# A change to a kernel

A Trainium2 kernel in raw Bass. Each change is traced through the code before it is run; then its result is given, and at the end why.

## The inputs

From the reference program:

~~~python
kernel_name = 'mk_adj_preln_d1_adj_r2_39692c'
_drawn_inputs = setup_inputs
def setup_inputs(seed: int=0):
    np.random.seed(seed)
    _w = jnp.asarray
    def _rec_inputs():
        import jax
        import jax.numpy as jnp
        _gk = jax.random.key(seed)
        x = -0.001547 + 1.001 * jax.random.normal(jax.random.fold_in(_gk, 1), (64, 128, 128), jnp.float32)
        _w = (1.0 + jnp.arange(128, dtype=jnp.float32)) ** (-0.5)
        _w = _w / _w.mean()
        _pij = jnp.clip(0.125 * _w[:, None] * _w[None, :], 0.0, 1.0)
        _a = jax.random.uniform(jax.random.fold_in(_gk, 2), (64, 128, 128)) < _pij
        _a = jnp.logical_or(_a, jnp.swapaxes(_a, -1, -2))
        _a = jnp.logical_or(_a, jnp.eye(128, dtype=bool))
        _af = _a.astype(jnp.float32)
        _af = _af * jax.random.uniform(jax.random.fold_in(_gk, 3), (64, 128, 128), jnp.float32, 0.05, 4.99997)
        adj = _af
        return (x, adj)
    x, adj = _rec_inputs()
    def _L0_gnn_setup():
        import jax, jax.numpy as jnp
        import numpy as np
        B, N, NAB, NF, NG = (8, 128, 128, 128, 64)
        CUTOFF = 5.0
        LN2 = float(np.log(2.0))
        def ssp(x):
            return jax.nn.softplus(x) - LN2
        key = jax.random.key(seed)
        ks = jax.random.split(key, 12)
        r = jax.random.normal(ks[0], (B, N, NAB), dtype=jnp.float32)
        e = jax.random.uniform(ks[1], (B, N, N), dtype=jnp.float32) * CUTOFF
        A = (jax.random.uniform(ks[2], (B, N, N)) < 0.3).astype(jnp.float32)
        s = 0.05
        W1 = jax.random.normal(ks[3], (NF, NG), dtype=jnp.float32) * s
        b1 = jnp.zeros((NF,), jnp.float32)
        W2 = jax.random.normal(ks[4], (NF, NF), dtype=jnp.float32) * s
        b2 = jnp.zeros((NF,), jnp.float32)
        Wa = jax.random.normal(ks[5], (NF, NAB), dtype=jnp.float32) * s
        Wd1 = jax.random.normal(ks[6], (NAB, NF), dtype=jnp.float32) * s
        bd1 = jnp.zeros((NAB,), jnp.float32)
        Wd2 = jax.random.normal(ks[7], (NAB, NAB), dtype=jnp.float32) * s
        bd2 = jnp.zeros((NAB,), jnp.float32)
        return {'r': r, 'e': e, 'A': A, 'W1': W1, 'b1': b1, 'W2': W2, 'b2': b2, 'Wa': Wa, 'Wd1': Wd1, 'bd1': bd1, 'Wd2': Wd2, 'bd2': bd2}
    _L0_gnn_all = _L0_gnn_setup()
    _L0_gnn_in = {k: v for k, v in _L0_gnn_all.items() if k in ('W1', 'b1', 'W2', 'b2', 'Wa', 'Wd1', 'bd1', 'Wd2', 'bd2')}
    del _L0_gnn_all
    return {'x': x, 'adj': adj, 'L0_gnn_W1': _L0_gnn_in['W1'], 'L0_gnn_b1': _L0_gnn_in['b1'], 'L0_gnn_W2': _L0_gnn_in['W2'], 'L0_gnn_b2': _L0_gnn_in['b2'], 'L0_gnn_Wa': _L0_gnn_in['Wa'], 'L0_gnn_Wd1': _L0_gnn_in['Wd1'], 'L0_gnn_bd1': _L0_gnn_in['bd1'], 'L0_gnn_Wd2': _L0_gnn_in['Wd2'], 'L0_gnn_bd2': _L0_gnn_in['bd2']}
def setup_inputs(seed=0):
    import zlib
    import numpy as np
    out = dict(_drawn_inputs(seed))
    spreads = {'L0_gnn_b1': (0.0, 0.1),
     'L0_gnn_b2': (0.0, 0.1),
     'L0_gnn_bd1': (0.0, 0.346),
     'L0_gnn_bd2': (0.0, 0.1)}
    factors = {}
    for name, (base, spread) in spreads.items():
        noise = np.random.default_rng([zlib.crc32(name.encode()), seed]).standard_normal(out[name].shape)
        drawn = base * np.exp(spread * noise) if base else spread * noise
        out[name] = jnp.asarray(drawn.astype(out[name].dtype))
    for name, factor in factors.items():
        out[name] = (out[name] * factor).astype(out[name].dtype)
    return out
~~~

## The kernel

This version passes the check below. Lines that stand in the diff are not repeated here, as marked.

~~~python
import numpy as np
import concourse.bass as bass
from concourse import mybir
# ... lines 4 to 18 stand in the diff
COEFF = float(np.float32(-0.5) / (WIDTH * WIDTH))
LN2 = 0.6931471805599453
# ... lines 21 to 34 stand in the diff
    fp32 = mybir.dt.float32
# ... lines 36 to 41 stand in the diff
            return ctx.enter_context(nc.sbuf_tensor(name, shape, dt))
        def ps(name, shape):
            return ctx.enter_context(nc.psum_tensor(name, shape, fp32))
        def sem(name):
            return ctx.enter_context(nc.semaphore(name))
        weights_sb = sb("weights_sb", [P, sum(COLUMNS.values())])
        def columns_of(name):
            names = list(COLUMNS)
            first = sum(COLUMNS[other] for other in names[:names.index(name)])
            return weights_sb[:, first:first + COLUMNS[name]]
        offs_col = columns_of("neg_offsets")
        b1_col, bd1_col = columns_of("b1"), columns_of("bd1")
        w1_nat = columns_of("w1")
        w1_sb = columns_of("w1_t")
        ident = columns_of("identity")
# ... lines 57 to 62 stand in the diff
        z_bound = sb("z_bound", [P, 2])
        z_most = sb("z_most", [1, 1])
# ... lines 65 to 98 stand in the diff
        own_step = sem("own_step")
# ... lines 100 to 215 stand in the diff
                dve.drain()
                nc.vector.bn_aggr(mean_var[:, :], stats[:, :]).then_inc(mean_done, 1)
                dve.wait_ge(mean_done, b + 1)
                nc.vector.tensor_scalar(var_eps[:, :], mean_var[:, 1:2], EPS, None, ALU.add).then_inc(var_ready, 1)
            def normalise(b):
# ... lines 221 to 238 stand in the diff
            def softplus_hidden(turn):
# ... lines 240 to 286 stand in the diff
                instruction.then_inc(own_step, 1)
                dve.wait_ge(own_step, steps[0])
            dve.wait_ge(batch_in, LOADS)
            norm_stats(0)
            dve.wait_ge(weights_in, WEIGHTS)
            own(nc.vector.scalar_tensor_tensor(out=w1_abs[:, :], in0=w1_nat[:, :], scalar=-1.0, in1=w1_nat[:, :],
                                               op0=ALU.mult, op1=ALU.max))
            own(nc.vector.scalar_tensor_tensor(out=z_bound[:, 1:2], in0=b1_col[:, :], scalar=-1.0, in1=b1_col[:, :],
                                               op0=ALU.mult, op1=ALU.max))
            own(nc.vector.tensor_reduce(z_bound[:, 0:1], w1_abs[:, :], AX, ALU.add))
            nc.vector.tensor_tensor(z_bound[:, 0:1], z_bound[:, 0:1], z_bound[:, 1:2], ALU.add).then_inc(bound_ready, 1)
            own(nc.vector.tensor_scalar(b1_shift[:, :], b1_col[:, :], -LN2, None, ALU.add))
            dve.wait_ge(bound_row, 1)
# ... lines 300 to 348 stand in the diff
            def ln_hidden(turn):
# ... lines 350 to 491 stand in the diff
    from concourse.bass_utils import run_bass_kernel_spmd
    distances = adj.reshape(B, GROUPS, QUARTERS, QT, 2, N).transpose(0, 2, 4, 3, 1, 5).reshape(B, QUARTERS, 2, QT, HALF)
    parts = {
        "neg_offsets": np.tile(-OFFSETS, 2).reshape(P, 1), "b1": L0_gnn_b1.reshape(P, 1), "bd1": L0_gnn_bd1.reshape(P, 1),
        "w1": L0_gnn_W1, "w1_t": np.tile(L0_gnn_W1.T, (2, 1)), "identity": np.eye(P, dtype=np.float32),
        "wa_t": L0_gnn_Wa.T, "w2_t": L0_gnn_W2.T, "wd1_t": L0_gnn_Wd1.T, "wd2_t": L0_gnn_Wd2.T,
        "b2": np.tile(L0_gnn_b2, (P, 1)), "bd2": np.tile(L0_gnn_bd2, (P, 1)),
    }
    arrays = {
        "x_t": x.transpose(1, 0, 2), "adj_t": adj.transpose(2, 0, 1), "distances": distances,
        "weights": np.concatenate([parts[name] for name in COLUMNS], axis=1),
    }
    arrays = {k: np.ascontiguousarray(v) for k, v in arrays.items()}
    nc = bacc.Bacc("TRN2", target_bir_lowering=False, num_devices=1)
    args = [nc.dram_tensor(k, v.shape, mybir.dt.from_np(v.dtype), kind="ExternalInput").ap() for k, v in arrays.items()]
    out_t = nc.dram_tensor("out_t", (P, B, F), mybir.dt.float32, kind="ExternalOutput").ap()
    gnn_kernel(nc, *args, out_t)
    got = run_bass_kernel_spmd(nc, [arrays], core_ids=[0]).results[0]["out_t"]
    return np.ascontiguousarray(got.transpose(1, 0, 2))
~~~

## The check

Each version is built for the chip and then run in the instruction-level simulator with its race detector on. The run must end, and the outputs must be finite and agree with the reference within bounds. A version can fail by a data race, a semaphore race, a deadlock, NaN or inf, wrong values, a read of memory that it has not written, or a refusal by the build. The simulator fills memory that was never written with NaN and refuses most reads of bytes that still belong to an earlier tile.

## Change 1, to the kernel above

~~~diff
--- before.py
+++ after.py
@@ -4,15 +4,16 @@
 from contextlib import ExitStack
 B, N, F, M = 64, 128, 128, 64
 P = 128
-ROWS_PER_TILE = 8
-TILES = N // ROWS_PER_TILE
 GROUPS = 4
 ROWS = N // GROUPS
 HALF = GROUPS * N
 QUARTERS = 4
-QT = TILES // QUARTERS
-SPLIT = 2
+QT = 4
+TILES = QUARTERS * QT
 PAIRS = TILES // 2
+CHUNKS = 4
+RING = 4
+R_RING = 4
 CUTOFF = 5.0
 OFFSETS = np.arange(M, dtype=np.float32) * np.float32(CUTOFF / (M - 1))
 WIDTH = OFFSETS[1] - OFFSETS[0]
@@ -21,14 +22,10 @@
 EXP_CEILING = 2.0 ** 60
 SAFE_Z = 40.0
 EPS = 1e-5
-SLOT_Y, SLOT_HIDDEN, SLOT_X, SLOT_RF, SLOT_OUT = 2, 4, 10, 12, 14
-SLOTS = [SLOT_Y, SLOT_HIDDEN, SLOT_X, SLOT_RF, SLOT_OUT]
-STEP_STATS, STEP_NORM = 5, 7
-STEP_LOADED = STEP_STATS
-QUARTER_STEPS = [6, 8, 12, 15]
-STEP_EXP, STEP_CEILING, STEP_LN, STEP_SOFTPLUS = 5, 7, 9, 11
-DIAG_STEP = ROWS + 1
-FIRST_SLOTS = 2
+SLOT_FIRST, SLOT_SECOND = 2, 5
+STEP_STATS, STEP_NORM, STEP_SQUARE_A = 0, 1, 1
+STEP_EXP, STEP_CEILING, STEP_LN, STEP_SOFTPLUS = 3, 3, 4, 4
+SLOTS = 4
 COLUMNS = {"neg_offsets": 1, "b1": 1, "bd1": 1, "w1": M, "w1_t": F, "identity": P, "wa_t": F, "w2_t": F,
            "wd1_t": F, "wd2_t": F, "b2": F, "bd2": F}
 def gnn_kernel(nc, x_t, adj_t, distances, weights, out_t):
@@ -36,6 +33,7 @@
     ALU = mybir.AluOpType
     ACT = mybir.ActivationFunctionType
     AX = mybir.AxisListType.X
+    squares = nc.dram_tensor("squares", (B, QUARTERS, 2, QT, HALF), fp32, kind="Internal").ap()
     ctx = ExitStack()
     with ctx:
         def sb(name, shape, dt=fp32):
@@ -57,6 +55,7 @@
         wa_sb, w2_sb = columns_of("wa_t"), columns_of("w2_t")
         wd1_sb, wd2_sb = columns_of("wd1_t"), columns_of("wd2_t")
         b2_all, bd2_all = columns_of("b2"), columns_of("bd2")
+        b2_col = sb("b2_col", [P, 1])
         w1_abs = sb("w1_abs", [P, M])
         b1_shift = sb("b1_shift", [P, 1])
         power_col = sb("power_col", [P, 1])
@@ -65,34 +64,38 @@
         z_safe = sb("z_safe", [1, 1], mybir.dt.int32)
         x_sb = sb("x_sb", [P, 2, F])
         adj_sb = sb("adj_sb", [P, 2, N])
-        diag = sb("diag", [P, N * DIAG_STEP])
+        adj_sq = sb("adj_sq", [P, N])
         stats = sb("stats", [P, 6])
         mean_var = sb("mean_var", [P, 2])
         var_eps = sb("var_eps", [P, 1])
         rstd = sb("rstd", [P, 1])
         xn = sb("xn", [P, F])
         xnt = sb("xnt", [P, N])
-        rf = sb("rf", [P, 2, F])
-        rf_b2 = sb("rf_b2", [P, F])
+        rft_next = sb("rft_next", [P, N])
+        rft = sb("rft", [P, N])
+        zeros = sb("zeros", [P, N])
         x_bd2 = sb("x_bd2", [P, 4, F])
-        y_sb = sb("y_sb", [P, F])
+        y_now = sb("y_now", [P, N])
         yt = sb("yt", [P, N])
         zd = sb("zd", [P, N])
         soft_d = sb("soft_d", [P, N])
         hd = sb("hd", [P, N])
         out_sb = sb("out_sb", [P, F])
-        dist_wide = sb("dist_wide", [P, QUARTERS, QT, HALF])
+        dist_wide = sb("dist_wide", [P, RING, 2, HALF])
+        sq_wide = sb("sq_wide", [P, RING, 2, 2, HALF])
         sq = sb("sq", [P, 2, 2, HALF])
-        gauss = sb("gauss", [P, 4, HALF])
-        soft = sb("soft", [P, 2, 2 * HALF])
-        h = sb("h", [P, 2, 2 * HALF])
-        msg = sb("msg", [P, 4, 2, HALF])
-        z_ps = ps("z_ps", [P, 2, 2 * HALF])
-        slot_ps = ps("slot_ps", [P, P])
-        filt_ps = ps("filt_ps", [P, 2, HALF])
-        y_ps = ps("y_ps", [P, HALF])
+        gauss = sb("gauss", [P, 2, 2, HALF])
+        soft = sb("soft", [P, CHUNKS * HALF])
+        h = sb("h", [P, 2, CHUNKS, HALF])
+        factor = sb("factor", [P, R_RING, 2, HALF])
+        product = sb("product", [P, CHUNKS, HALF])
+        z_ps = ps("z_ps", [P, CHUNKS, HALF])
+        filt_ps = ps("filt_ps", [P, CHUNKS, HALF])
+        z_all = z_ps[:, :, :].rearrange("p c e -> p (c e)")
+        slot_a, slot_b = z_ps[:, CHUNKS - 1, 0:P], z_ps[:, CHUNKS - 1, P:2 * P]
         first_ps = filt_ps[:, 0, 0:P]
         bound_ps = filt_ps[0:1, 1, 0:P]
+        b2_ps = filt_ps[:, 2, 0:P]
         weights_in = sem("weights_in")
         batch_in = sem("batch_in")
         cleared = sem("cleared")
@@ -100,116 +103,163 @@
         bound_ready = sem("bound_ready")
         bound_row = sem("bound_row")
         flag_set = sem("flag_set")
-        diag_zeroed = sem("diag_zeroed")
-        diag_set = sem("diag_set")
-        wide_in = [sem(f"wide_in_{k}") for k in range(QUARTERS)]
+        adj_squared = sem("adj_squared")
+        squares_stored = sem("squares_stored")
+        dist_in = [sem(f"dist_in_{k}") for k in range(RING)]
+        sq_in = [sem(f"sq_in_{k}") for k in range(RING)]
         sq_done = sem("sq_done")
         gauss_done = sem("gauss_done")
         z_ready = sem("z_ready")
+        z_taken = sem("z_taken")
         exp_done = sem("exp_done")
         clamp_done = sem("clamp_done")
         ln_done = sem("ln_done")
         h_done = sem("h_done")
-        filt_ready = sem("filt_ready")
-        msg_done = sem("msg_done")
-        summed = sem("summed")
-        y_done = sem("y_done")
+        half_a = sem("half_a")
+        half_b = sem("half_b")
+        filt_a = sem("filt_a")
+        filt_b = sem("filt_b")
+        filt_taken = sem("filt_taken")
+        factor_done = sem("factor_done")
+        y_ready = sem("y_ready")
+        rft_set = sem("rft_set")
         slot_ready = sem("slot_ready")
         slot_done = sem("slot_done")
         mean_done = sem("mean_done")
         var_ready = sem("var_ready")
         rstd_done = sem("rstd_done")
         xn_done = sem("xn_done")
-        rf_b2_done = sem("rf_b2_done")
         soft_d_exp = sem("soft_d_exp")
         soft_d_cut = sem("soft_d_cut")
         soft_d_ln = sem("soft_d_ln")
         hd_done = sem("hd_done")
         out_written = sem("out_written")
-        FILT_CREDIT, MSG_CREDIT, Y_CREDIT, OUT_CREDIT = 2, 8, 1, 32
-        def slot_count(b, slot):
-            return FIRST_SLOTS + len(SLOTS) * b + SLOTS.index(slot) + 1
+        A_CREDIT, B_CREDIT, TAKEN_CREDIT, Y_CREDIT, OUT_CREDIT = 2, 6, 16, 1, 32
+        FIRST_SLOTS = 3
+        LOADS = 16 * 2
+        WEIGHTS = 16
+        def slots_before(b):
+            return FIRST_SLOTS + SLOTS * b
+        def loads_of(b, p):
+            return 16 * ((PAIRS // RING) * b + p // RING + 1)
         block = ctx.enter_context(nc.Block())
-        LOADS = 16 * 2
         @block.sync
         def _(sp):
             def load(b, buf):
                 sp.dma_start(x_sb[:, buf, :], x_t[:, b, :]).then_inc(batch_in, 16)
-                sp.dma_start(adj_sb[:, buf, :], adj_t[:, b, :]).then_inc(batch_in, 16)
-            def load_wide(k, source):
-                for u in range(2):
-                    sp.dma_start(dist_wide[u * M:(u + 1) * M, k, :, :],
-                                 distances[source, k, u, :, :].partition_broadcast(M)).then_inc(wide_in[k], 16)
-            def batch(b, following, stores):
-                for k in range(QUARTERS):
-                    sp.wait_ge(sq_done, PAIRS * b + QT // 2 * (k + 1))
-                    load_wide(k, b + 1)
-                    if k == 1:
-                        sp.wait_ge(diag_set, QUARTERS * (b + 1) + 1)
+                flat = distances[b, :, :, :, :].rearrange("k u t (r e) -> (k u t r) e", e=N)
+                sp.dma_start(adj_sb[:, buf, :], flat).then_inc(batch_in, 16)
+            def load_dist(b, p):
+                t = 2 * (p % 2)
+                source = distances[b, p // 2, :, t:t + 2, :].unsqueeze(1).broadcast_to([2, M, 2, HALF])
+                sp.dma_start(dist_wide[:, p % RING, :, :], source).then_inc(dist_in[p % RING], 16)
+            def store_squares(b):
+                sp.wait_ge(adj_squared, b + 1)
+                flat = squares[b, :, :, :, :].rearrange("k u t (r e) -> (k u t r) e", e=N)
+                sp.dma_start(flat, adj_sq[:, :]).then_inc(squares_stored, 16)
+            def load_squares(b, p):
+                t = 2 * (p % 2)
+                sp.dma_start(sq_wide[:, p % RING, :, :, :],
+                             squares[b, p // 2, :, t:t + 2, :].partition_broadcast(P)).then_inc(sq_in[p % RING], 16)
+            def batch(b, following, last):
+                for p in range(PAIRS):
+                    g = b * PAIRS + p
+                    ahead = p + 6
+                    if not last or ahead < PAIRS:
+                        sp.wait_ge(sq_done, g + 3)
+                        load_dist(b + ahead // PAIRS, ahead % PAIRS)
+                    if p == 2 and not last:
+                        store_squares(b + 1)
+                    ahead = p + RING
+                    if not last or ahead < PAIRS:
+                        if ahead == PAIRS:
+                            sp.wait_ge(squares_stored, 16 * (b + 2))
+                        sp.wait_ge(factor_done, 2 * g + 2)
+                        load_squares(b + ahead // PAIRS, ahead % PAIRS)
+                    if p == SLOT_FIRST + 1 and following is not None:
+                        sp.wait_ge(xn_done, b + 1)
+                        sp.wait_ge(adj_squared, b + 1)
+                        sp.wait_ge(rstd_done, b + 1)
                         load(following, b % 2)
-                if stores:
-                    sp.wait_ge(slot_done, slot_count(b, SLOT_OUT))
-                    sp.dma_start(out_t[:, b - 1, :], out_sb[:, :]).then_inc(out_written, 16)
             sp.sem_inc(out_written, OUT_CREDIT)
-            load_wide(0, 0)
+            load_dist(0, 0)
             load(0, 0)
             sp.dma_start(weights_sb[:, :], weights).then_inc(weights_in, 16)
-            for k in range(1, QUARTERS):
-                load_wide(k, 0)
+            load_dist(0, 1)
+            store_squares(0)
+            load_dist(0, 2)
+            load_dist(0, 3)
+            sp.wait_ge(squares_stored, 16)
+            for p in range(RING):
+                load_squares(0, p)
             sp.wait_ge(batch_in, LOADS)
             load(1, 1)
+            for p in range(RING, RING + 2):
+                sp.wait_ge(sq_done, p - RING + 1)
+                load_dist(0, p)
+            def store(b, count):
+                sp.wait_ge(slot_done, count)
+                sp.dma_start(out_t[:, b, :], out_sb[:, :]).then_inc(out_written, 16)
             batch(0, 2, False)
             with sp.Fori(1, B - 2) as b:
-                batch(b, b + 2, True)
-            batch(B - 2, B - 1, True)
-            for k in range(2):
-                sp.wait_ge(sq_done, PAIRS * (B - 1) + QT // 2 * (k + 1))
-                load_wide(k, B - 1)
-            for b, count in ((B - 1, slot_count(B - 1, SLOT_OUT)), (B, slot_count(B, SLOT_HIDDEN) + 1)):
-                sp.wait_ge(slot_done, count)
-                sp.dma_start(out_t[:, b - 1, :], out_sb[:, :]).then_inc(out_written, 16)
+                batch(b, b + 2, False)
+                store(b - 1, slots_before(b + 1))
+            batch(B - 2, None, False)
+            store(B - 3, slots_before(B - 1))
+            batch(B - 1, None, True)
+            store(B - 2, slots_before(B - 1) + 2)
+            store(B - 1, slots_before(B - 1) + 4)
             sp.wait_ge(out_written, OUT_CREDIT + 16 * B)
-        WEIGHTS = 16
         @block.gpsimd
         def _(pool):
-            def set_diag(b, q):
-                r = ROWS // QUARTERS
-                to = diag[:, :].rearrange("p (c r s) -> p c r s", c=GROUPS, r=ROWS)[:, :, q * r:(q + 1) * r, 0]
-                a = adj_sb[:, b % 2, :].rearrange("p (c r) -> p c r", c=GROUPS)[:, :, q * r:(q + 1) * r]
-                nc.gpsimd.tensor_tensor(to, a, a, ALU.mult).then_inc(diag_set, 1)
             def norm_help(b):
                 nc.gpsimd.tensor_tensor(x_bd2[:, b % 4, :], x_sb[:, b % 2, :], bd2_all[:, :], ALU.add)
                 pool.wait_ge(var_ready, b + 1)
                 nc.gpsimd.tensor_tensor(rstd[:, :], var_eps[:, :], power_col[:, :], ALU.pow).then_inc(rstd_done, 1)
-            def rf_by_b2(b, count):
-                pool.wait_ge(slot_done, count)
-                nc.gpsimd.tensor_tensor(rf_b2[:, :], rf[:, b % 2, :], b2_all[:, :], ALU.mult).then_inc(rf_b2_done, 1)
-            nc.gpsimd.memset(diag[:, :], 0.0).then_inc(diag_zeroed, 1)
-            pool.wait_ge(batch_in, LOADS)
-            pool.wait_ge(weights_in, WEIGHTS)
-            pool.wait_ge(cleared, 3)
-            norm_help(0)
-            pool.wait_ge(diag_zeroed, 1)
-            for q in range(QUARTERS):
-                set_diag(0, q)
-            rf_by_b2(0, FIRST_SLOTS)
-            with pool.Fori(0, B) as b:
+            def square_adj(b, stored):
+                if stored is not None:
+                    pool.wait_ge(squares_stored, stored)
+                nc.gpsimd.tensor_tensor(adj_sq[:, :], adj_sb[:, b % 2, :], adj_sb[:, b % 2, :],
+                                        ALU.mult).then_inc(adj_squared, 1)
+            def take_rft(b):
+                pool.drain()
+                pool.wait_ge(slot_done, slots_before(b))
+                nc.gpsimd.tensor_tensor(rft[:, :], rft_next[:, :], zeros[:, :], ALU.add).then_inc(rft_set, 1)
+                pool.wait_ge(rft_set, b + 1)
+            def factors(b, n):
+                t = b * TILES + n
+                p = n // 2
+                pool.wait_ge(sq_in[p % RING], loads_of(b, p))
+                pool.wait_ge(filt_taken, TAKEN_CREDIT - 2 * (R_RING - 1) + 2 * t)
+                nc.gpsimd.tensor_tensor(
+                    factor[:, n % R_RING, :, :].rearrange("p u (c j) -> p u c j", c=GROUPS),
+                    sq_wide[:, p % RING, :, n % 2, :].rearrange("p u (c j) -> p u c j", c=GROUPS),
+                    rft[:, None, None, :].broadcast_to([P, 2, GROUPS, N]), ALU.mult).then_inc(factor_done, 1)
+            def batch(b, last):
+                take_rft(b)
                 for n in range(TILES):
-                    if n == STEP_LOADED:
+                    factors(b, n)
+                    if last:
+                        continue
+                    if n == 2 * STEP_STATS + 1:
                         pool.wait_ge(batch_in, LOADS * (b + 2))
                         norm_help(b + 1)
-                    if n == SLOT_RF + 1:
-                        rf_by_b2(b + 1, slot_count(b, SLOT_RF))
-                    if n in QUARTER_STEPS:
-                        q = QUARTER_STEPS.index(n)
-                        pool.wait_ge(summed, MSG_CREDIT + 2 * TILES * b + 2 * QT * (q + 1))
-                        set_diag(b + 1, q)
+                    if n == 2 * STEP_SQUARE_A + 1:
+                        square_adj(b + 1, 16 * (b + 1))
+            pool.wait_ge(batch_in, LOADS)
+            square_adj(0, None)
+            pool.wait_ge(weights_in, WEIGHTS)
+            pool.wait_ge(cleared, 4)
+            norm_help(0)
+            with pool.Fori(0, B - 1) as b:
+                batch(b, False)
+            batch(B - 1, True)
         @block.vector
         def _(dve):
-            dve.sem_inc(msg_done, FILT_CREDIT)
-            dve.sem_inc(y_done, Y_CREDIT)
-            nc.vector.memset(y_sb[:, :], 0.0).then_inc(cleared, 1)
+            dve.sem_inc(filt_taken, TAKEN_CREDIT)
+            nc.vector.memset(yt[:, :], 0.0).then_inc(cleared, 1)
             nc.vector.memset(x_bd2[:, 3, :], 0.0).then_inc(cleared, 1)
+            nc.vector.memset(zeros[:, :], 0.0).then_inc(cleared, 1)
             nc.vector.memset(power_col[:, :], -0.5).then_inc(cleared, 1)
             def norm_stats(b):
                 nc.vector.bn_stats(stats[:, :], x_sb[:, b % 2, :])
@@ -221,18 +271,14 @@
                 dve.wait_ge(rstd_done, b + 1)
                 nc.vector.tensor_scalar(xn[:, :], x_sb[:, b % 2, :], mean_var[:, 0:1], rstd[:, 0:1],
                                         ALU.subtract, ALU.mult).then_inc(xn_done, 1)
-            def take_x(src, count):
-                dve.wait_ge(slot_ready, count)
+            def take_x(src):
                 nc.vector.tensor_scalar(xnt[:, :], src, 0.0, None, ALU.max).then_inc(slot_done, 1)
-            def take_rf(b, src, count):
-                dve.wait_ge(slot_ready, count)
-                nc.vector.tensor_copy(rf[:, b % 2, :], src).then_inc(slot_done, 1)
-            def take_y(count):
-                dve.wait_ge(slot_ready, count)
-                nc.vector.tensor_copy(yt[:, :], slot_ps[:, :]).then_inc(slot_done, 1)
-            def take_hidden(count):
-                dve.wait_ge(slot_ready, count)
-                nc.vector.tensor_scalar(zd[:, :], slot_ps[:, :], bd1_col[:, 0:1], None, ALU.add).then_inc(slot_done, 1)
+            def take_rf(b, src):
+                if b is not None:
+                    dve.wait_ge(rft_set, b)
+                nc.vector.tensor_copy(rft_next[:, :], src).then_inc(slot_done, 1)
+            def take_hidden(src):
+                nc.vector.tensor_scalar(zd[:, :], src, bd1_col[:, 0:1], None, ALU.add).then_inc(slot_done, 1)
             def cut_hidden(turn):
                 dve.wait_ge(soft_d_exp, turn)
                 nc.vector.tensor_scalar(soft_d[:, :], soft_d[:, :], EXP_CEILING, None, ALU.min).then_inc(soft_d_cut, 1)
@@ -240,47 +286,75 @@
                 dve.wait_ge(soft_d_ln, turn)
                 nc.vector.scalar_tensor_tensor(out=hd[:, :], in0=zd[:, :], scalar=-LN2, in1=soft_d[:, :],
                                                op0=ALU.add, op1=ALU.max).then_inc(hd_done, 1)
-            def take_out(b, count, written):
-                dve.wait_ge(slot_ready, count)
+            def take_out(b, src, written):
                 dve.wait_ge(out_written, written)
-                nc.vector.tensor_tensor(out_sb[:, :], slot_ps[:, :], x_bd2[:, b % 4, :], ALU.add).then_inc(slot_done, 1)
-            def slot(b, n):
-                if n == SLOT_Y:
-                    take_y(slot_count(b, n))
-                if n == SLOT_HIDDEN:
-                    take_hidden(slot_count(b, n))
-                if n == SLOT_X:
-                    take_x(slot_ps[:, :], slot_count(b, n))
-                if n == SLOT_RF:
-                    take_rf(b + 1, slot_ps[:, :], slot_count(b, n))
-                if n == SLOT_OUT:
-                    take_out(b + 3, slot_count(b, n), 16 * b + 16)
-            def between(b, n):
-                if n == STEP_STATS:
+                nc.vector.tensor_tensor(out_sb[:, :], src, x_bd2[:, b % 4, :], ALU.add).then_inc(slot_done, 1)
+            def slot(b, p, last):
+                if p == SLOT_FIRST:
+                    dve.wait_ge(slot_ready, slots_before(b) + 2 - last)
+                    take_hidden(slot_b)
+                    if not last:
+                        take_x(slot_a)
+                if p == SLOT_SECOND:
+                    dve.wait_ge(slot_ready, slots_before(b) + 4 - 2 * last)
+                    take_out(b + 3, slot_b, 16 * b + 16)
+                    if not last:
+                        take_rf(b + 1, slot_a)
+            def take_y(b):
+                dve.wait_ge(filt_taken, TAKEN_CREDIT + CHUNKS * PAIRS * b)
+                nc.vector.tensor_copy(yt[:, :], y_now[:, :]).then_inc(y_ready, 1)
+            def between(b, p, last):
+                if p == STEP_STATS and not last:
                     dve.wait_ge(batch_in, LOADS * (b + 2))
                     norm_stats(b + 1)
-                if n == STEP_NORM:
+                if p == STEP_NORM and not last:
                     normalise(b + 1)
-                if n == STEP_CEILING:
+                if p == STEP_CEILING:
                     cut_hidden(b + 1)
-                if n == STEP_SOFTPLUS:
+                if p == STEP_SOFTPLUS:
                     softplus_hidden(b + 1)
-            def clamp(tile, buf):
-                dve.wait_ge(exp_done, tile + 1)
-                nc.vector.tensor_scalar(soft[:, buf, :], soft[:, buf, :], EXP_CEILING, None, ALU.min).then_inc(clamp_done, 1)
-            def messages(t, b, n):
-                buf = n % 4
-                slot(b, n)
-                for u in range(2):
-                    dve.wait_ge(filt_ready, 2 * t + u + 1)
-                    dve.wait_ge(summed, 2 * t + u + 1)
-                    nc.vector.tensor_tensor(msg[:, buf, u, :].rearrange("p (c f) -> p c f", c=GROUPS),
-                                            filt_ps[:, u, :].rearrange("p (c f) -> p c f", c=GROUPS),
-                                            rf[:, b % 2, None, :].broadcast_to([P, GROUPS, F]),
-                                            ALU.mult).then_inc(msg_done, 1)
-            def take_sum(b):
-                dve.wait_ge(summed, MSG_CREDIT + 2 * TILES * (b + 1))
-                nc.vector.tensor_copy(y_sb[:, :], y_ps[:, 0:F]).then_inc(y_done, 1)
+            def chunk(b, p, c):
+                g = b * PAIRS + p
+                n = 2 * p + c // 2
+                if c == 1:
+                    dve.wait_ge(filt_a, A_CREDIT + g + 1)
+                else:
+                    dve.wait_ge(filt_b, B_CREDIT + 3 * g + (c + 3) // 2)
+                dve.wait_ge(factor_done, b * TILES + n + 1)
+                for r in range(GROUPS):
+                    i = r * ROWS + 2 * n + c % 2
+                    edges = slice(r * N, (r + 1) * N)
+                    last = nc.vector.scalar_tensor_tensor(
+                        out=product[:, c, edges], in0=filt_ps[:, c, edges], scalar=b2_col[:, 0:1],
+                        in1=factor[:, n % R_RING, c % 2, edges], op0=ALU.add, op1=ALU.mult,
+                        accum_out=y_now[:, i:i + 1])
+                last.then_inc(filt_taken, 1)
+            def clamp(g):
+                dve.wait_ge(exp_done, g + 1)
+                nc.vector.tensor_scalar(soft[:, :], soft[:, :], EXP_CEILING, None, ALU.min).then_inc(clamp_done, 1)
+            def softplus(g, buf):
+                dve.wait_ge(ln_done, g + 1)
+                nc.vector.scalar_tensor_tensor(out=h[:, buf, :, :].rearrange("p c e -> p (c e)"), in0=z_all,
+                                               scalar=b1_shift[:, 0:1], in1=soft[:, :],
+                                               op0=ALU.add, op1=ALU.max).then_inc(h_done, 1)
+                dve.wait_ge(h_done, g + 1)
+                dve.sem_inc(z_taken, 1)
+            def batch(b, last, safe_z):
+                dve.wait_ge(y_ready, Y_CREDIT + b)
+                for p in range(PAIRS):
+                    chunk(b, p, 0)
+                    if safe_z:
+                        slot(b, p, last)
+                    chunk(b, p, 1)
+                    chunk(b, p, 2)
+                    if not safe_z:
+                        if not last or p + 1 < PAIRS:
+                            clamp(b * PAIRS + p + 1)
+                            softplus(b * PAIRS + p + 1, (p + 1) % 2)
+                        slot(b, p, last)
+                    between(b, p, last)
+                    chunk(b, p, 3)
+                take_y(b + 1)
             steps = [0]
             def own(instruction):
                 steps[0] += 1
@@ -300,49 +374,58 @@
             own(nc.vector.tensor_reduce(z_most[:, :], bound_ps, AX, ALU.max))
             nc.vector.tensor_scalar(z_safe[:, :], z_most[:, :], SAFE_Z, None, ALU.is_le).then_inc(flag_set, 1)
             normalise(0)
-            take_x(first_ps, 1)
-            take_rf(0, first_ps, 2)
+            dve.wait_ge(slot_ready, 1)
+            nc.vector.tensor_copy(b2_col[:, :], b2_ps[:, 0:1]).then_inc(slot_done, 1)
+            dve.wait_ge(slot_ready, 2)
+            take_x(first_ps)
+            dve.wait_ge(slot_ready, 3)
+            take_rf(None, first_ps)
+            dve.wait_ge(slot_done, FIRST_SLOTS)
             dve.wait_ge(flag_set, 1)
             safe = dve.value_load(z_safe[0:1, 0:1], min_val=0, max_val=1)
             with dve.If(safe > 0):
-                with dve.Fori(0, B) as b:
-                    for n in range(TILES):
-                        t = b * TILES + n
-                        messages(t, b, n)
-                        between(b, n)
-                    take_sum(b)
+                with dve.Fori(0, B - 1) as b:
+                    batch(b, False, True)
+                batch(B - 1, True, True)
             with dve.Else():
-                clamp(0, 0)
-                with dve.Fori(0, B) as b:
-                    for n in range(TILES):
-                        t = b * TILES + n
-                        buf = n % 2
-                        dve.wait_ge(ln_done, t + 1)
-                        nc.vector.scalar_tensor_tensor(out=h[:, buf, :], in0=z_ps[:, buf, :], scalar=b1_shift[:, 0:1],
-                                                       in1=soft[:, buf, :], op0=ALU.add, op1=ALU.max).then_inc(h_done, 1)
-                        clamp(t + 1, 1 - buf)
-                        messages(t, b, n)
-                        between(b, n)
-                    take_sum(b)
-            take_y(slot_count(B, SLOT_Y))
-            take_hidden(slot_count(B, SLOT_HIDDEN))
+                clamp(0)
+                softplus(0, 0)
+                with dve.Fori(0, B - 1) as b:
+                    batch(b, False, False)
+                batch(B - 1, True, False)
+            dve.wait_ge(slot_ready, slots_before(B - 1) + 2)
+            take_hidden(slot_b)
             cut_hidden(B + 1)
             softplus_hidden(B + 1)
-            take_out(B - 1, slot_count(B, SLOT_HIDDEN) + 1, 16 * B + 16)
+            dve.wait_ge(slot_ready, slots_before(B - 1) + 3)
+            take_out(B - 1, slot_b, 16 * B + 16)
         @block.scalar
         def _(act):
-            def square(b, n):
-                k = n % TILES // QT
-                act.wait_ge(wide_in[k], 32 * (b + n // TILES + 1))
-                nc.scalar.activation(sq[:, n // 2 % 2, :, :], dist_wide[:, k, n % QT:n % QT + 2, :], ACT.Square,
+            def square(b, p, used):
+                if used is not None:
+                    act.wait_ge(gauss_done, used)
+                act.wait_ge(dist_in[p % RING], loads_of(b, p))
+                nc.scalar.activation(sq[:, p % 2, :, :], dist_wide[:, p % RING, :, :], ACT.Square,
                                      bias=offs_col[:, 0:1]).then_inc(sq_done, 1)
-            def gaussians(b, n):
-                act.wait_ge(sq_done, PAIRS * b + n // 2 + 1)
-                nc.scalar.activation(gauss[:, n % 4:n % 4 + 2, :], sq[:, n // 2 % 2, :, :], ACT.Exp,
-                                     scale=COEFF).then_inc(gauss_done, 1)
-            def exp_z(tile, buf):
-                act.wait_ge(z_ready, tile + 1)
-                nc.scalar.activation(soft[:, buf, :], z_ps[:, buf, :], ACT.Exp, bias=b1_col[:, 0:1]).then_inc(exp_done, 1)
+            def gaussians(b, p):
+                act.wait_ge(sq_done, PAIRS * b + p + 1)
+                nc.scalar.activation(gauss[:, p % 2, :, :], sq[:, p % 2, :, :], ACT.Exp, scale=COEFF).then_inc(gauss_done, 1)
+            def exp_z(g, safe_z, read):
+                act.wait_ge(z_ready, 2 * g + 2)
+                if read is not None:
+                    act.wait_ge(h_done, read)
+                nc.scalar.activation(soft[:, :], z_all, ACT.Exp,
+                                     bias=b1_col[:, 0:1]).then_inc(z_taken if safe_z else exp_done, 1)
+            def ln_z(g, buf, safe_z):
+                act.wait_ge(filt_a, A_CREDIT - 1 + g)
+                act.wait_ge(filt_b, B_CREDIT - 3 + 3 * g)
+                if safe_z:
+                    act.wait_ge(z_taken, g + 1)
+                    nc.scalar.activation(h[:, buf, :, :].rearrange("p c e -> p (c e)"), soft[:, :], ACT.Ln, bias=0.5,
+                                         scale=0.5).then_inc(h_done, 1)
+                else:
+                    act.wait_ge(clamp_done, g + 1)
+                    nc.scalar.activation(soft[:, :], soft[:, :], ACT.Ln, bias=0.5, scale=0.5).then_inc(ln_done, 1)
             def exp_hidden(count):
                 act.wait_ge(slot_done, count)
                 nc.scalar.activation(soft_d[:, :], zd[:, :], ACT.Exp).then_inc(soft_d_exp, 1)
@@ -350,142 +433,138 @@
                 act.wait_ge(soft_d_cut, turn)
                 nc.scalar.activation(soft_d[:, :], soft_d[:, :], ACT.Ln, bias=0.5,
                                      scale=0.5).then_inc(soft_d_ln, 1)
-            def between(b, n):
-                if n == STEP_EXP:
-                    exp_hidden(slot_count(b, SLOT_HIDDEN))
-                if n == STEP_LN:
-                    ln_hidden(b + 1)
+            def batch(b, last, safe_z):
+                for p in range(PAIRS):
+                    g = b * PAIRS + p
+                    more = not last or p + 2 < PAIRS
+                    over = (p + 2) // PAIRS
+                    if more:
+                        square(b + over, (p + 2) % PAIRS, g + 1)
+                    ln_z(g, p % 2, safe_z)
+                    if more:
+                        gaussians(b + over, (p + 2) % PAIRS)
+                    if p == STEP_EXP:
+                        exp_hidden(slots_before(b) + 1)
+                    if p == STEP_LN:
+                        ln_hidden(b + 1)
+                    if not last or p + 1 < PAIRS:
+                        exp_z(g + 1, safe_z, g + 1)
             nc.scalar.preload_act_table_set("natural_log_exp_and_others")
-            act.wait_ge(cleared, 3)
+            act.wait_ge(cleared, 4)
             act.wait_ge(weights_in, WEIGHTS)
-            for n in (0, 2):
-                square(0, n)
-                gaussians(0, n)
-            square(0, 4)
+            for p in range(2):
+                square(0, p, None)
+                gaussians(0, p)
             act.wait_ge(flag_set, 1)
             safe = act.value_load(z_safe[0:1, 0:1], min_val=0, max_val=1)
-            exp_z(0, 0)
             with act.If(safe > 0):
-                with act.Fori(0, B) as b:
-                    for n in range(TILES):
-                        t = b * TILES + n
-                        buf = n % 2
-                        act.wait_ge(exp_done, t + 1)
-                        nc.scalar.activation(h[:, buf, :], soft[:, buf, :], ACT.Ln, bias=0.5,
-                                             scale=0.5).then_inc(h_done, 1)
-                        if n % 2 == 1:
-                            square(b, n + 5)
-                        exp_z(t + 1, 1 - buf)
-                        if n % 2 == 0:
-                            gaussians(b, n + 4)
-                        between(b, n)
+                exp_z(0, True, None)
+                with act.Fori(0, B - 1) as b:
+                    batch(b, False, True)
+                batch(B - 1, True, True)
             with act.Else():
-                with act.Fori(0, B) as b:
-                    for n in range(TILES):
-                        t = b * TILES + n
-                        buf = n % 2
-                        act.wait_ge(clamp_done, t + 1)
-                        nc.scalar.activation(soft[:, buf, :], soft[:, buf, :], ACT.Ln, bias=0.5,
-                                             scale=0.5).then_inc(ln_done, 1)
-                        if n % 2 == 1:
-                            square(b, n + 5)
-                        exp_z(t + 1, 1 - buf)
-                        if n % 2 == 0:
-                            gaussians(b, n + 4)
-                        between(b, n)
-            exp_hidden(slot_count(B, SLOT_HIDDEN))
+                exp_z(0, False, None)
+                with act.Fori(0, B - 1) as b:
+                    batch(b, False, False)
+                batch(B - 1, True, False)
+            exp_hidden(slots_before(B - 1) + 3)
             ln_hidden(B + 1)
         @block.tensor
         def _(pe):
-            def filter1(b, n):
-                pe.wait_ge(gauss_done, PAIRS * b + n // 2 + 1)
-                for q in range(SPLIT):
-                    for u in range(2):
-                        rows = slice(u * M, (u + 1) * M)
-                        part = slice(q * (HALF // SPLIT), (q + 1) * (HALF // SPLIT))
-                        last = nc.tensor.matmul(z_ps[:, n % 2, u * HALF + part.start:u * HALF + part.stop],
-                                                w1_sb[rows, :], gauss[rows, n % 4, part], start=True, stop=True)
-                last.then_inc(z_ready, 1)
-            def filter2(t, buf):
-                pe.wait_ge(h_done, t + 1)
-                for u in range(2):
-                    pe.wait_ge(msg_done, 2 * t + u + 1)
-                    for c in range(GROUPS):
-                        k = u * HALF + c * N
-                        last = nc.tensor.matmul(filt_ps[:, u, c * F:(c + 1) * F], h[:, buf, k:k + N], w2_sb[:, :],
-                                                start=True, stop=True)
-                    last.then_inc(filt_ready, 1)
-            def start_sum(b):
-                pe.wait_ge(y_done, Y_CREDIT + b)
-                pe.wait_ge(rf_b2_done, b + 1)
-                pe.wait_ge(diag_set, QUARTERS * (b + 1))
-                nc.tensor.matmul(y_ps[:, 0:F], diag[:, 0:N * DIAG_STEP:DIAG_STEP], rf_b2[:, :], start=True, stop=False)
-            def add_up(t, n):
-                for u in range(2):
-                    pe.wait_ge(msg_done, FILT_CREDIT + 2 * t + u + 1)
-                    row = 2 * n + u
-                    for c in range(GROUPS):
-                        columns = c * ROWS * DIAG_STEP + row * ROWS
-                        last = nc.tensor.matmul(y_ps[c * ROWS:c * ROWS + row + 1, 0:F],
-                                                diag[:, columns:columns + row + 1],
-                                                msg[:, n % 4, u, c * F:(c + 1) * F],
-                                                start=False, stop=row == ROWS - 1)
-                    last.then_inc(summed, 1)
-            def transpose_y():
-                nc.tensor.transpose(slot_ps[:, :], y_sb[:, :], ident[:, :]).then_inc(slot_ready, 1)
-            def hidden():
-                nc.tensor.matmul(slot_ps[:, :], wd1_sb[:, :], yt[:, :], start=True, stop=True).then_inc(slot_ready, 1)
+            def filter1(buf, c):
+                t, u = c // 2, c % 2
+                rows = slice(u * M, (u + 1) * M)
+                return nc.tensor.matmul(z_ps[:, c, :], w1_sb[rows, :], gauss[rows, buf, t, :], start=True, stop=True)
+            def filter2(buf, c, part, first):
+                rows = slice(part * M, (part + 1) * M)
+                return nc.tensor.matmul(filt_ps[:, c, :], w2_sb[rows, :], h[rows, buf, c, :],
+                                        start=first, stop=not first)
             def transpose_x(b, to):
                 pe.wait_ge(xn_done, b + 1)
                 nc.tensor.transpose(to, xn[:, :], ident[:, :]).then_inc(slot_ready, 1)
             def project(to):
-                nc.tensor.matmul(to, xnt[:, :], wa_sb[:, :], start=True, stop=True).then_inc(slot_ready, 1)
+                nc.tensor.matmul(to, wa_sb[:, :], xnt[:, :], start=True, stop=True).then_inc(slot_ready, 1)
+            def hidden(turn):
+                pe.wait_ge(y_ready, turn)
+                nc.tensor.matmul(slot_b, wd1_sb[:, :], yt[:, :], start=True, stop=True).then_inc(slot_ready, 1)
             def output(turn):
                 pe.wait_ge(hd_done, turn)
-                nc.tensor.matmul(slot_ps[:, :], hd[:, :], wd2_sb[:, :], start=True, stop=True).then_inc(slot_ready, 1)
-            def slot(b, n):
-                if n in SLOTS:
-                    pe.wait_ge(slot_done, slot_count(b, n) - 1)
-                if n == SLOT_Y:
-                    pe.wait_ge(y_done, Y_CREDIT + b)
-                    transpose_y()
-                if n == SLOT_HIDDEN:
-                    hidden()
-                if n == SLOT_X:
-                    transpose_x(b + 1, slot_ps[:, :])
-                if n == SLOT_RF:
-                    project(slot_ps[:, :])
-                if n == SLOT_OUT:
+                nc.tensor.matmul(slot_b, hd[:, :], wd2_sb[:, :], start=True, stop=True).then_inc(slot_ready, 1)
+            def slot(b, p, last):
+                if p == SLOT_FIRST:
+                    if not last:
+                        transpose_x(b + 1, slot_a)
+                    hidden(Y_CREDIT + b)
+                if p == SLOT_SECOND:
+                    if not last:
+                        pe.wait_ge(slot_done, slots_before(b) + 2)
+                        project(slot_a)
                     output(b + 1)
-            pe.sem_inc(summed, MSG_CREDIT)
-            pe.wait_ge(cleared, 3)
+            def pair(b, p, last):
+                g = b * PAIRS + p
+                buf = p % 2
+                low, high = 0, 1
+                more = not last or p + 2 < PAIRS
+                pe.wait_ge(h_done, g + 1)
+                pe.wait_ge(filt_taken, TAKEN_CREDIT - 3 + CHUNKS * g)
+                filter2(buf, 0, low, True).then_inc(half_a, 1)
+                pe.wait_ge(filt_taken, TAKEN_CREDIT - 2 + CHUNKS * g)
+                filter2(buf, 1, high, True).then_inc(half_b, 1)
+                pe.wait_ge(filt_taken, TAKEN_CREDIT - 1 + CHUNKS * g)
+                filter2(buf, 2, low, True).then_inc(half_a, 1)
+                pe.wait_ge(half_a, 3 * g + 1)
+                filter2(buf, 0, high, False).then_inc(filt_b, 1)
+                pe.wait_ge(half_b, g + 1)
+                filter2(buf, 1, low, False).then_inc(filt_a, 1)
+                pe.wait_ge(half_a, 3 * g + 2)
+                filter2(buf, 2, high, False).then_inc(filt_b, 1)
+                if more:
+                    pe.wait_ge(z_taken, g + 2)
+                    slot(b, p, last)
+                    pe.wait_ge(gauss_done, g + 3)
+                    filter1(buf, 0)
+                    filter1(buf, 1)
+                pe.wait_ge(filt_taken, TAKEN_CREDIT + CHUNKS * g)
+                filter2(buf, 3, low, True).then_inc(half_a, 1)
+                if more:
+                    if p == SLOT_FIRST:
+                        pe.wait_ge(slot_done, slots_before(b) + 2 - last)
+                    if p == SLOT_SECOND:
+                        pe.wait_ge(slot_done, slots_before(b) + 4 - 2 * last)
+                    filter1(buf, 3).then_inc(z_ready, 1)
+                    filter1(buf, 2).then_inc(z_ready, 1)
+                pe.wait_ge(half_a, 3 * g + 3)
+                filter2(buf, 3, high, False).then_inc(filt_b, 1)
+            pe.sem_inc(filt_a, A_CREDIT)
+            pe.sem_inc(filt_b, B_CREDIT)
+            pe.sem_inc(y_ready, Y_CREDIT)
+            pe.wait_ge(cleared, 4)
             pe.wait_ge(weights_in, WEIGHTS)
             pe.wait_ge(bound_ready, 1)
             nc.tensor.matmul(bound_ps, z_bound[:, 0:1], ident[:, :], start=True, stop=True).then_inc(bound_row, 1)
+            nc.tensor.transpose(b2_ps, b2_all[:, :], ident[:, :]).then_inc(slot_ready, 1)
+            transpose_x(0, first_ps)
+            pe.wait_ge(gauss_done, 1)
             filter1(0, 0)
-            transpose_x(0, first_ps)
             filter1(0, 1)
-            pe.wait_ge(slot_done, 1)
+            filter1(0, 2).then_inc(z_ready, 1)
+            filter1(0, 3).then_inc(z_ready, 1)
+            pe.wait_ge(slot_done, 2)
             project(first_ps)
             pe.wait_ge(slot_done, FIRST_SLOTS)
             pe.wait_ge(flag_set, 1)
-            with pe.Fori(0, B) as b:
-                for n in range(TILES):
-                    t = b * TILES + n
-                    buf = n % 2
-                    slot(b, n)
-                    filter2(t, buf)
-                    filter1(b, n + 2)
-                    if n == 1:
-                        start_sum(b)
-                    if n % 2 == 1:
-                        add_up(t - 1, n - 1)
-                        add_up(t, n)
-            pe.wait_ge(y_done, Y_CREDIT + B)
-            transpose_y()
-            pe.wait_ge(slot_done, slot_count(B, SLOT_Y))
-            hidden()
-            pe.wait_ge(slot_done, slot_count(B, SLOT_HIDDEN))
+            pe.wait_ge(z_taken, 1)
+            pe.wait_ge(gauss_done, 2)
+            filter1(1, 0)
+            filter1(1, 1)
+            filter1(1, 2).then_inc(z_ready, 1)
+            filter1(1, 3).then_inc(z_ready, 1)
+            with pe.Fori(0, B - 1) as b:
+                for p in range(PAIRS):
+                    pair(b, p, False)
+            for p in range(PAIRS):
+                pair(B - 1, p, True)
+            hidden(Y_CREDIT + B)
             output(B + 1)
 def kernel(x, adj, L0_gnn_W1, L0_gnn_b1, L0_gnn_W2, L0_gnn_b2, L0_gnn_Wa, L0_gnn_Wd1, L0_gnn_bd1, L0_gnn_Wd2, L0_gnn_bd2):
     import concourse.bacc as bacc
~~~

### Trace

1. Hunks in order.
- Constants: `ROWS_PER_TILE`, `SPLIT` and the old step lists go. `QT = 4`, TILES 16, PAIRS 8, `CHUNKS`, `RING`, `R_RING` = 4, slots at p=2 and p=5, `SLOTS = 4`.
- DRAM scratch `squares` added.
- Buffers: `diag`, `rf`, `msg` go; `adj_sq`, `rft_next`, `rft`, `zeros`, `y_now`, `sq_wide`, `factor`, `product` arrive. PSUM: `z_ps` and `filt_ps`, four banks each; `slot_a`/`slot_b` lie in `z_ps` bank 3.
- Semaphores: `half_a/b`, `filt_a/b`, `filt_taken`, `z_taken`, `y_ready`, `rft_set`, ring semaphores.
- SP: ring loads, square store and reload, output stores with new counts.
- Pool: squares, `rft`, factors. Vector: chunk multiply-reduce, slots, tail. Scalar: pair-sized Square/Exp/Ln. PE: filter2 split in two row halves, slots, tail.

2. PSUM space: 4 × 512 fp32 for each of `z_ps` and `filt_ps` is 8 banks, the whole 16 KiB. `y_ps` and the old `slot_ps` are gone, so it fits exactly.

3. Does filter2 put two row tiles into one bank at once? Chunk 0 low increments `half_a` to 3g+1, and `pe.wait_ge(half_a, 3 * g + 1)` precedes chunk 0 high. Chunk 1 high precedes low through `half_b` g+1. Chunk 2 uses 3g+2, chunk 3 uses 3g+3. Each first half has `start=first`, so the second accumulates on set bits. The PSUM page of the Trainium skill warns that different row tiles in one bank need software ordering, and these waits supply it.

4. Does PE overwrite `filt_ps` under the Vector read? Chunk 0 of pair g waits `TAKEN_CREDIT - 3 + 4g` = 16+4(g-1)+1, chunk 0 of g-1 taken. At g=0 that is 13 against credit 16; at g=1 it is 17. Chunk 3 waits 16+4g, all four. Vector takes chunks in order 0,1,2,3. Its waits: `filt_b` 6+3g+1, +2, +3 for chunks 0, 2, 3, and `filt_a` 2+g+1 for chunk 1, matching PE's increment order. The initial `bound_ps`, `first_ps`, `b2_ps` reads are covered by `flag_set` and `slot_done` 3.

5. `h` reuse: `ln_z(g)` waits `filt_a` 1+g and `filt_b` 3+3g, that is g-1 finished pairs, so pair g-2 has left that buffer. The z banks: pair g waits `z_taken` g+2, meaning z of pair g+1 has been consumed, before writing z of g+2. `exp_z(g+1)` waits `z_ready` 2g+4; two increments per pair make that exact.

6. Rings. `factors` waits `loads_of(b, p)` = 16(2b + p//4 + 1): p=0 gives 16, p=4 gives 32, next batch p=0 gives 48. `sq_wide` slots are reloaded after `factor_done` 2g+2. `dist_wide` for p+6 reuses the slot of p+2, after `sq_done` g+3. The factor ring waits `filt_taken` 10+2t: at t=4 this is 18, tile 0's two chunks done.

7. `squares` through DRAM: the store waits `adj_squared` b+1; reload of the next batch at p=4 waits `squares_stored` 16(b+2). `square_adj(b+1)` overwrites `adj_sq` only after 16(b+1). Input reload into buffer b%2 waits `xn_done`, `adj_squared` and `rstd_done` at b+1, and `factor_done` by then implies pool passed `batch_in` for b+1, so two loads do not share the semaphore in flight.

8. `y_now` column index: r·32 + 2n + c%2 covers 0..127 for n 0..15. `take_y` waits 16 + 32(b+1)... corrected: `CHUNKS * PAIRS` is 32 per batch, and it is called with b+1, so all chunks are done. Overwriting `yt` at the end of batch b is safe because the slot at p=2 waited for `hidden`'s `slot_ready`.

9. Ordinary slots. Three first slots, then per batch PE increments `slot_ready` for transpose_x, hidden, project, output. Vector waits `slots_before(b)+2` and `+4`. PE refills bank 3 only after `slot_done` +2 or +4. At b=0 these are 5 and 7, and they balance. Is `slot` reached on PE in the last batch? `more` at p=5 is 7 < 8, so yes.

10. Last batch, b=63: `slots_before(63)` = 3+252 = 255. PE skips transpose_x and project. hidden at p=2 makes `slot_ready` 256; output at p=5 makes 257. Vector waits 2-1 → 256 and 4-2 → 257. These agree. After the loop PE issues `hidden(Y_CREDIT + B)`, making 258, then `output(B+1)`, making 259.

11. The Vector tail reads: `dve.wait_ge(slot_ready, slots_before(B - 1) + 2)` then `take_hidden(slot_b)`. That is 257, already reached by the last batch's output, which `take_out` at p=5 waited for. The final hidden makes 258. Does anything else order the read? `take_y(B)` raises `y_ready` to 65, which releases PE's final `hidden`; the following Vector wait passes without regard to it. `take_y` orders Vector before PE only up to that copy; the later `take_hidden` read and PE's write of `slot_b` are both after it, with no edge between them.

12. Is the off-by-one compensated elsewhere? Scalar's tail waits `slot_done` at `slots_before(B - 1) + 3` = 258 and SP's stores wait 257 and 259, both numbering final hidden as the third. So Vector is one short. Next, `dve.wait_ge(slot_ready, slots_before(B - 1) + 3)` is 258, satisfied by the final hidden, while `take_out` needs output at 259. Vector's `hd_done` releases PE's output matmul, so this read of `slot_b` is unordered with that write as well. It is the same bank and all partitions: the PSUM page of the Trainium skill says a TensorE write and a VectorE read at once on one bank and quadrant is a collision.

13. Would it hang first? Vector's two tail slots still raise `slot_done` to 258 and 259, so Scalar and SP are released; `soft_d_exp` B+1 and `hd_done` B+1 arrive. `out_written` for the final `take_out` needs 1040 = 32+16·63, the stores 0..62; store 62 waits 257 only. No cycle.

14. Remaining: `b2_col` is written before chunk use on the same engine, with `slot_done` 3 waited. Vector, not GpSimd, reads PSUM, and `scalar_tensor_tensor` has only one PSUM tensor. `load_dist` pairs a four-dimensional source with a three-dimensional destination of equal count; the Trainium skill does not say whether the builder minds.

15. Weighing: the steady loops balance, and the builder question is only possible. The tail's `slot_ready` waits are one short on every schedule, on both the safe and unsafe branches. The stale read would also give a wrong final batch, but with the race detector on, the unordered read of `slot_b` against PE's write should be reported first. The forecast is a data race on PSUM.

Verdict before the run: it fails with a data race (chance of passing: 4 in 100).

### Result

The version failed with a data race.

~~~text
PsumBankConflict: PSUM bank conflict (core 0): DVE READ(z_ps) and the earlier PE WRITE(z_ps) both use PSUM bank 3, partitions 0-31, and nothing orders them: the earlier instruction is PE instruction #6403 and engine DVE is only synchronized with PE instructions through #6402.
Prior Instruction I-3150 :  PE Matmult wait:S[y_ready]>=65 out=[dt.float32@z_ps_set+1664:[[2048, 128], [1, 128]]] in=[dt.float32@yt_set:[[128, 128], [1, 128]], dt.float32@weights_sb_set+579:[[1091, 128], [1, 128]]] start_tensor_calc=True stop_tensor_calc=True tile_size=(128, 128) tile_position=(0, 0)  update:S[slot_ready]++1
Current Instruction I-1916 : DVE TensorScalarPtr wait:S[slot_ready]>=257 out=[dt.float32@zd_set:[[128, 128], [1, 128]]] in=[dt.float32@z_ps_set+1664:[[2048, 128], [1, 128]], dt.float32@weights_sb_set+2:[[1091, 128], [1, 1]]] op0=AluOpType.add reverse0=False op1=AluOpType.bypass reverse1=False apply_transpose=False is_tensor_scalar_addr=False is_scalar_tensor_tensor=False is_tensor_tensor_scan=False negate_second_output=False  update:S[slot_done]++1
~~~

## Trying a fix

Steps 11 and 12 found this fault: the message's DVE read waits for `slot_ready` 257, while PE #6403, gated by `y_ready` 65, raises it to 258. Both tail waits need one more, 258 and 259, the numbering that Scalar and SP already use.

~~~diff
--- before.py
+++ after.py
@@ -394,9 +394,9 @@
                     batch(b, False, False)
                 batch(B - 1, True, False)
-            dve.wait_ge(slot_ready, slots_before(B - 1) + 2)
+            dve.wait_ge(slot_ready, slots_before(B - 1) + 3)
             take_hidden(slot_b)
             cut_hidden(B + 1)
             softplus_hidden(B + 1)
-            dve.wait_ge(slot_ready, slots_before(B - 1) + 3)
+            dve.wait_ge(slot_ready, slots_before(B - 1) + 4)
             take_out(B - 1, slot_b, 16 * B + 16)
         @block.scalar
~~~

The final `hidden` makes 258 and `output` makes 259, so each tail read now follows its own matmul. No cycle arises: `y_ready` 65 precedes the first wait, and `hd_done` 65 precedes the second. The reported instruction lies after the loops, so little remains unexecuted. A wrong value, checked only at the end, is the main risk; the edge order, column index and matmul operands appear consistent, which favours a pass. Chance of passing: 88 in 100.

The patched version passed the check.

The pass confirms both waits: each tail read of `slot_b` now follows its own matmul, with no deadlock and values within bounds; the patched version was not run on a chip. The patch cures the fault, adds no order beyond these dependences, and gives up no part of the change. Neither edit was run alone, and the `If` branch that the inputs did not select stays untested. No other printed tail count needs mending.

## Why change 1 failed

The rule is arithmetic of the code: where only a semaphore wait orders a read after its producer, the wait must name at least the count that this producer reaches. Before the change the tail's `take_hidden(slot_count(B, SLOT_HIDDEN))` named its own slot. On a chip the short waits could do harm too: the collision that step 12 names can give the reader wrong data, and an earlier read takes an older product.

The trace in hindsight. Steps 10 to 12 decided it, and they hold: they counted the last increments and found no edge after `take_y(B)`.

Step 12's second fault, `take_out` waiting for 258 where the output is 259, is a separate unordered read that the message does not name; the patched version removes it with `+ 4`. The failing run already settled step 14's doubt about the `load_dist` shapes for the builder, since the race was reported in the simulator, after the build. Step 13's finding of no hang is not tested by the failing run, which reports only the race; the patched version did end.

To carry over. When the last batch of a loop is peeled and skips some producers, recount the shared semaphore after it and compare every engine's tail wait with the increment of its own producer.
